# A change to a kernel

A Trainium2 kernel in raw Bass. Each change is traced through the code before it is run; then its result is given, and at the end why.

## The inputs

From the reference program:

~~~python
kernel_name = 'mk_prb_d2_jaxref_r8_1d0f7b'
~~~

The reference program's inputs, by name, type and shape:

~~~text
L0_attn_resid_pre: float32 [4, 256, 256]
L0_attn_W_Q: float32 [16, 256, 128]
L0_attn_W_K: float32 [16, 256, 128]
L0_attn_W_V: float32 [16, 256, 128]
L0_attn_W_O: float32 [16, 128, 256]
L0_attn_b_Q: float32 [16, 128]
L0_attn_b_K: float32 [16, 128]
L0_attn_b_V: float32 [16, 128]
L0_attn_b_O: float32 [256]
L0_ffn_w12: float32 [8, 256, 256]
L0_ffn_w3: float32 [8, 256, 128]
L0_ffn_router_w: float32 [8, 256]
L0_ffn_expert_bias: float32 [8]
L0_ffn_sw1: float32 [1024, 256]
L0_ffn_sw2: float32 [1024, 256]
L0_ffn_sw3: float32 [256, 1024]
L1_attn_W_qkv: float32 [8192, 256]
L1_attn_W_z: float32 [4096, 256]
L1_attn_W_b: float32 [32, 256]
L1_attn_W_a: float32 [32, 256]
L1_attn_conv_w: float32 [8192, 1, 4]
L1_attn_dt_bias: float32 [32]
L1_attn_A_log: float32 [32]
L1_attn_norm_w: float32 [128]
L1_attn_W_out: float32 [256, 4096]
L1_ffn_gate_w: float32 [256, 8]
L1_ffn_up_w: float32 [256, 1024]
L1_ffn_down_w: float32 [1024, 256]
L1_ffn_expert_weight: float32 [256, 256]
L1_ffn_ln_gamma: float32 [256]
L1_ffn_ln_beta: float32 [256]
~~~

## The kernel

This version passes the check below. Parts that the changes do not touch are left out, as marked.

~~~python
from contextlib import ExitStack
import numpy as np
import concourse.bass as bass
from concourse import mybir
F32 = mybir.dt.float32
BF16 = mybir.dt.bfloat16
I32 = mybir.dt.int32
ALU = mybir.AluOpType
ACT = mybir.ActivationFunctionType
X = mybir.AxisListType.X
P = 128
B, S, D = 4, 256, 256
T = B * S
NT = T // P
KT = D // P
HALF = T // 2
HEADS = 16
EXPERTS = 8
SCALE = 1.0 / float(np.sqrt(128.0))
# ... lines 20 to 22 left out
LEVELS = (2, 4, 8, 16, 32, 64)
# ... lines 24 to 34 left out
def layer0_phase(nc, x, xnT, acc, tables, cols_of, a, norm_w, comb_dram, psum, cleared):
    with ExitStack() as ctx:
# ... lines 37 to 78 left out
        front = ("st agg var std_ready rstd_ready xn turned copied copied_odd logits_ready exp_ready step comb_ready comb_turned "
                 "rows_ready ones_ready ones_stored rows_stored bias_done").split()
# ... lines 81 to 87 left out
        names = ("qk_ready", "v_ready", "gu_ready", "s_ready", "tr_ready", "pv_ready", "o_ready",
                 "rope_done", "rot_done", "v_done", "th_done", "gate_done", "h_done", "hc_done", "masked",
                 "max_done", "nb_done", "ab_done", "e_done", "w_done", "sum_done", "sume_done", "rs_done",
                 "wn_done", "wT_done", "z_done", "acc_done")
# ... lines 92 to 103 left out
        LAST = HEADS - 1
        def loop(engine, body):
# ... lines 106 to 110 left out
            body(HEADS // 2 - 1, 0, LAST - 1)
            body(HEADS // 2 - 1, 1, LAST)
        def after(j, slot, i):
            return None if isinstance(i, int) and i == LAST else (j + slot, 1 - slot, i + 1)
        OUT_BANK = (4, 5, 0, 1)
        @block.sync
        def _(sp):
# ... lines 118 to 144 left out
            sp.wait_ge(s["acc_done"], LAST * 4)
            for sem in (*fr.values(), *x_in, ident_in, tables_in, router_in, acc_in):
                sp.sem_clear(sem)
                cleared.append(sem.num)
        @block.tensor
        def _(pe):
# ... lines 151 to 155 left out
            def scores(i, b):
                pe.wait_ge(s["rot_done"], i * 4 + 3 + b // 2)
                if b < 2:
                    need(pe, s["acc_done"], (i - 1) * 4 + b + 1)
                else:
                    pe.wait_ge(s["masked"], i * 4 + b - 1)
                ps = psum[4 + b % 2]
                q, k = qT[:, 0, b * S:(b + 1) * S], qT[:, 1, b * S:(b + 1) * S]
                pe.matmul(ps[:, 0:2 * P], q[:, P:2 * P], k, start=True, stop=True)
                pe.matmul(ps[:, 2 * P:3 * P], q[:, 0:P], k[:, 0:P], start=True, stop=True).then_inc(s["s_ready"], 1)
# ... lines 166 to 189 left out
            def out(slot, i, n, nxt):
# ... lines 191 to 196 left out
                ps = psum[OUT_BANK[n]]
                for q in range(2):
                    t = 2 * n + q
                    pe.matmul(ps[:, q * D:(q + 1) * D], zT[:, t * P:(t + 1) * P], wide(slot, 0), start=True, stop=False)
                    last = pe.matmul(ps[:, q * D:(q + 1) * D], hidc[:, t * P:(t + 1) * P], wide(slot, 1),
# ... lines 202 to 206 left out
            def body(j, slot, i):
# ... lines 208 to 222 left out
                need(pe, s["acc_done"], i * 4)
# ... lines 224 to 266 left out
        def _(dve):
# ... lines 268 to 312 left out
            def add_out(i, n):
                dve.wait_ge(s["o_ready"], i * 4 + n + 1)
                need(dve, s["acc_done"], (i - 1) * 4 + n + 1)
# ... lines 316 to 318 left out
                dve.tensor_tensor(pair, pair, psum[OUT_BANK[n]][:, :].rearrange("p (q d) -> p q d", q=2),
                                  ALU.add).then_inc(s["acc_done"], 1)
            def body(j, slot, i):
# ... lines 322 to 338 left out
                if nxt:
                    nj, ns, ni = nxt
                    dve.wait_ge(w_ready[ns], nj * 32 + 32)
                    for n in range(4):
                        rope_tile(ns, ni, n)
# ... lines 344 to 430 left out
        def _(act):
            def tanh_half(i, h):
                act.wait_ge(s["gu_ready"], i * 2 + h + 1)
                act.activation(gate_th[:, h, :], psum[2 * h][:, :], ACT.Tanh, scale=0.5).then_inc(s["th_done"], 1)
            def exps(i, b):
# ... lines 436 to 440 left out
                act.activation(ex[:, b, 0:2 * P], ab[:, b, 0:2 * P], ACT.Exp, bias=nb[:, b, 0:1], scale=SCALE)
                act.activation(ex[:, b, 2 * P:3 * P], ab[:, b, 2 * P:3 * P], ACT.Exp, bias=nb[:, b, 1:2],
                               scale=SCALE).then_inc(s["e_done"], 1)
            def norm(i, b):
                act.wait_ge(s["rs_done"], i * 4 + b + 1)
                act.activation(wn[:, b, 0:2 * P], wts[:, b, 0:2 * P], ACT.Copy, scale=rsum[:, b, 0:1])
                act.activation(wn[:, b, 2 * P:3 * P], wts[:, b, 2 * P:3 * P], ACT.Copy,
                               scale=rsum[:, b, 1:2]).then_inc(s["wn_done"], 1)
            def turned(i, b):
                act.wait_ge(s["tr_ready"], i * 4 + b + 1)
                act.activation(wT[:, b % 2, :], psum[6][:, 0:3 * P], ACT.Copy).then_inc(s["wT_done"], 1)
            def copy_z(i, h):
                act.wait_ge(s["pv_ready"], i * 2 + h + 1)
                act.activation(zT[:, h * HALF:(h + 1) * HALF], psum[7][:, :], ACT.Copy).then_inc(s["z_done"], 1)
# ... lines 455 to 474 left out
            for h in range(2):
                act.wait_ge(fr["turned"], 2 * h + 1)
                act.activation(xnT[:, 0, h * HALF:(h + 1) * HALF], psum[4 + 2 * h][:, :], ACT.Copy).then_inc(fr["copied"], 1)
            act.wait_ge(fr["logits_ready"], 1)
            act.activation(r["den"][:, :, :], psum[7][:, 0:NT * EXPERTS].rearrange("p (t e) -> p t e", t=NT),
                           ACT.Exp, scale=-1.0).then_inc(fr["exp_ready"], 1)
            loop(act, body)
def layer1_phase(nc, xnT, acc, y, ident, tabs, a, norm_w, g_dram, psum, cleared):
    with ExitStack() as ctx:
# ... lines 484 to 488 left out
        pre = [m.sb(f"d_pre{k}", [P, B, S + 3]) for k in range(2)]
        sil = [m.sb(f"d_sil{c}", [P, B, S]) for c in range(4)]
# ... lines 491 to 527 left out
            we = e.sb("f_we", [P, KT, D])
            pos = e.sb("f_pos", [P, 2, HALF])
            hid = e.sb("f_hid", [P, 2, T])
            logits = e.sb("f_logits", [P, NT, EXPERTS])
            best = e.sb("f_best", [P, NT, EXPERTS])
            gain = e.sb("f_gain", [P, NT])
        f_y = [yT[v][:, :].rearrange("p (t d) -> p t d", d=D) for v in range(2)]
        UNITS = 8
        qk = [m.sb(f"d_qk{b}", [P, 3, P]) for b in range(B)]
        N = [m.sb(f"d_N{v}", [P, B, 3, P]) for v in range(2)]
        Nb = [m.sb(f"d_Nb{v}", [P, B, 2, P], BF16) for v in range(2)]
        V = [m.sb(f"d_V{v}", [P, B, 2, P]) for v in range(2)]
        Rb = [m.sb(f"d_Rb{v}", [P, B, P], BF16) for v in range(2)]
        Tm = [m.sb(f"d_T{v}", [P, 8, P], BF16) for v in range(2)]
        TT = [m.sb(f"d_TT{v}", [P, 8, P], BF16) for v in range(2)]
        Wv = [m.sb(f"d_W{v}", [P, B, 2, P]) for v in range(2)]
        Nh = [m.sb(f"d_Nh{v}", [P, B, 2, P], BF16) for v in range(2)]
        Nm = [m.sb(f"d_Nm{v}", [P, B, 2, P], BF16) for v in range(2)]
        Nl = Nb
        W0b = [m.sb(f"d_W0b{v}", [P, B, P], BF16) for v in range(2)]
        dWb = [m.sb(f"d_dWb{v}", [P, B, P], BF16) for v in range(2)]
        ysq = [Wv[v][:, :, :, :].rearrange("p b c d -> p (b c) d") for v in range(2)]
        early_names = ("n_st n_agg n_var n_std n_rstd n_xn n_turned n_copied n_copied_odd g_raw g_abs g_exp g_log g_bexp g_blog g_ones g_soft "
                       "g_sums g_turned g_stored g_neg g_ready b_ready up_ready pos_done hid_done down_done best_done gain_done "
                       "logits_done shared_done moe_ready fy_done f_st f_agg f_var f_std f_rstd unit_done gam_done bet_done added "
                       "ident_done first_done").split()
        ev = {n: m.sem(f"e_{n}") for n in early_names}
        fw_in = [m.sem(f"e_fw_in{k}") for k in range(4)]
        c_in = m.sem("e_c_in")
        c_late = m.sem("e_c_late")
        names = ("proj_ready z_ready ssq_ready vt_ready kk_ready t1_ready x_ready x_seen tn_ready ttn_ready "
# ... lines 559 to 565 stand in the diff
        wo_in = [m.sem(f"d_wo_in{k}") for k in range(2)]
        def cols(slot, o, n):
            return w[slot][:, o:o + n]
        OZ, OC = 4 * KT * P, 4 * KT * P + KT * 2 * P
        def left(a, lv):
            return a.rearrange("p n (g two w) -> p n two g w", two=2, w=lv)[:, :, 0]
        def right(a, lv):
            return a.rearrange("p n (g two w) -> p n two g w", two=2, w=lv)[:, :, 1]
        LAST = HEADS - 1
        OUT_BANK = (2, 3, 0, 1)
        def loop(engine, body, begun=0):
            for i in range(begun, HEADS):
                body(i // 2, i % 2, i)
        def after(j, slot, i):
            return None if isinstance(i, int) and i == LAST else (j + slot, 1 - slot, i + 1)
        w_dram = a["w1"]
        block = ctx.enter_context(nc.Block())
        @block.sync
        def _(sp):
            def body(j, slot, i):
                need(sp, s["z_ready"], (i - 1) * 4)
                if not (isinstance(i, int) and i == 0):
                    sp.dma_start(w[slot][:, :], w_dram[bass.ds(i, 1), :, 0:W1]).then_inc(w_in[slot], 16)
                need(sp, s["y_done"], (i - 1) * 4)
                for v in range(2):
                    row = g_dram[bass.ds(i * 2 + v, 1), :].rearrange("o (b t) -> o b t", b=B)
                    sp.dma_start(dec[slot][v][:, :, 0:2, :].rearrange("p b c t -> p b (c t)"),
                                 row.partition_broadcast(P)).then_inc(dec_in[slot], 16)
                    sp.dma_start(dec[slot][v][:, :, 2, :], row[:, :, P:S].partition_broadcast(P)).then_inc(dec_in[slot], 16)
                need(sp, s["out_ready"], (i - 1) * 4)
                sp.dma_start(wo[slot][:, :, :], w_dram[bass.ds(i, 1), :, W1:W1 + 2 * D].rearrange("o p (v d) -> o p v d", v=2)
                             ).then_inc(wo_in[slot], 16)
            def unit_weights(u):
                need(sp, ev["down_done"], u - 3)
                sp.dma_start(fw[u % 4][:, :], a["w2"][u]).then_inc(fw_in[u % 4], 16)
            for dst, src in ((wa[:, :, :], a["wa"]), (wbg[:, :, :], a["wbg"]), (gcols[:, :], a["gate_cols"])):
                sp.dma_start(dst, src).then_inc(c_in, 16)
            sp.dma_start(w[0][:, :], w_dram[0, :, 0:W1]).then_inc(w_in[0], 16)
            for u in range(4):
                unit_weights(u)
            for dst, src in ((we[:, :, :], a["expert_w"]), (gamma[:, :], a["ln_gamma"].unsqueeze(0).partition_broadcast(P)),
                             (beta[:, :], a["ln_beta"].unsqueeze(0).partition_broadcast(P))):
                sp.dma_start(dst, src).then_inc(c_late, 16)
            sp.wait_ge(ev["g_sums"], B)
            sp.dma_start(g_dram, G[:, :]).then_inc(ev["g_stored"], 16)
            sp.wait_ge(ev["g_stored"], 16)
            body(0, 0, 0)
            for u in range(4, UNITS):
                unit_weights(u)
            loop(sp, body, 1)
        @block.tensor
        def _(pe):
            def project(slot, i, c, h, parts=(0, 1)):
                bank = (2 * c + h) % 4
                if 0 not in parts:
                    pass
                elif c < 2:
                    need(pe, s["sz_done"], (i - 1) * 4 + bank + 1)
                else:
                    pe.wait_ge(s["pre_done"], i * 8 + bank + 1)
                    if c == 2:
                        need(pe, s["yt_done"], (i - 2) * 4 + bank + 1)
                    else:
                        need(pe, s["acc_done"], (i - 2) * 4 + h + 1)
                for k in parts:
                    last = pe.matmul(psum[bank][:, :], cols(slot, (c * KT + k) * P, P),
                                     xnT[:, k, h * HALF:(h + 1) * HALF], start=(k == 0), stop=(k == KT - 1))
                if 1 in parts:
                    last.then_inc(s["proj_ready"], 1)
            def project_z(slot, i, n, parts=(0, 1)):
                if 0 not in parts:
                    pass
                elif n < 2:
                    pe.wait_ge(s["pre_done"], i * 8 + 5 + n)
                    need(pe, s["acc_done"], (i - 2) * 4 + 3 + n)
                elif n == 2:
                    pe.wait_ge(s["kss_done"], i * 3 + 3)
                else:
                    pe.wait_ge(s["kss_done"], i * 3 + 2)
                if isinstance(i, int) and i == 0 and n >= 2:
                    pe.wait_ge(ev["fy_done"], 2 * n + 2)
                for q in parts:
                    t = 2 * n + q
                    for k in range(KT):
                        last = pe.matmul(psum[n][:, q * 2 * P:(q + 1) * 2 * P], xnT[:, k, t * P:(t + 1) * P],
                                         cols(slot, OZ + k * 2 * P, 2 * P), start=(k == 0), stop=(k == KT - 1))
                if 1 in parts:
                    last.then_inc(s["z_ready"], 1)
            def norms(i, c, h):
                pe.wait_ge(s["sq_done"], i * 2 + c + 1)
                pe.wait_ge(s["pre_done"], i * 8 + 7 + c)
                for t in range(4 * h, 4 * h + 4):
                    last = pe.matmul(psum[2 + c][:, t * 64:(t + 1) * 64], sq[c][:, t * P:(t + 1) * P], onesf[:, 0:64],
                                     start=True, stop=True)
                if h:
                    last.then_inc(s["ssq_ready"], 1)
            def turn_v(i):
                if isinstance(i, int) and i == 0:
                    pe.wait_ge(ev["shared_done"], 4)
                for v in range(2):
                    pe.wait_ge(s["sil_done"], i * 4 + 3 + v)
                    vf = sil[2 + v][:, :, :].rearrange("p b t -> p (b t)")
                    for h in range(2):
                        need(pe, s["y_done"], (i - 1) * 4 + 2 * v + h + 1)
# ... lines 670 to 673 left out
            def products(i, b):
# ... lines 675 to 680 left out
                kb, qb = (sil[c][:, b, :] for c in (1, 0))
# ... lines 682 to 685 left out
            def invert(i, fill, after_turn):
# ... lines 687 to 718 left out
                for li in range(len(LEVELS)):
# ... lines 720 to 722 left out
                    for f in fill[li][0]:
# ... lines 724 to 726 left out
                    for f in fill[li][1]:
                        f()
                grow(len(LEVELS) - 1, 1)
            def apply(i, v, c, a):
# ... lines 731 to 736 left out
                if k == 0:
                    pe.wait_ge(s["tt_done"], i * 12 + 11 + v)
                    pe.wait_ge(s["vb_done"], i * 4 + 2 * v + 1)
                elif k == 3:
                    pe.wait_ge(s["r2b_done"], i * 2 + v + 1)
                else:
                    pe.wait_ge(s["r_done"], i * 10 + 2 * (3 * c + a - 1) + v + 1)
# ... lines 744 to 747 left out
            def residual(i, v, c, a):
                if a == 0:
                    pe.wait_ge(s["w0_done"], i * 4 + 2 * c + v + 1)
                    pe.wait_ge(s["nm_done"], i * 2 + v + 1)
                    parts = ((Nh, W0b), (Nm, W0b))
                else:
                    pe.wait_ge(s["nl_done"], i * 2 + v + 1)
                    pe.wait_ge(s[f"dw_done{v}"], i * 2 + c + 1)
                    parts = ((Nl, W0b), (Nh, dWb), (Nm, dWb))
                for n, (coef, vec) in enumerate(parts):
                    for b in range(B):
                        last = pe.matmul(psum[5 + 2 * v][:, b * P:(b + 1) * P], coef[v][:, b, c, :], vec[v][:, b, :],
                                         start=(a == 0 and n == 0 and b == 0), stop=(a == 1 and n == 2), skip_group_check=True)
                last.then_inc(s["resid_ready"], 1)
            def link(i, v):
                pe.wait_ge(s[f"wup_done{v}"], i * 2 + 1)
                for b in range(B):
                    last = pe.matmul(psum[5 + 2 * v][:, b * P:(b + 1) * P], N[v][:, b, 1, :], Wv[v][:, b, 0, :],
                                     start=True, stop=True)
                last.then_inc(s["resid_ready"], 1)
            def outputs(i, slot, v, h):
                pe.wait_ge(s[f"wup_done{v}"], i * 2 + 2)
                pe.wait_ge(s["p_done"], i * 8 + 8)
                bank = 4 + 2 * v + h
                g = dec[slot][v]
                for q in range(2):
                    b = 2 * h + q
                    o = q * 2 * P
                    pe.matmul(psum[bank][:, o:o + P], g[:, b, 0, :], Wv[v][:, b, 0, :], start=True, stop=True)
                    pe.matmul(psum[bank][:, o + P:o + 2 * P], g[:, b, 1, :], Wv[v][:, b, 0, :], start=True, stop=False)
                    last = pe.matmul(psum[bank][:, o + P:o + 2 * P], g[:, b, 2, :], Wv[v][:, b, 1, :],
                                     start=False, stop=True)
                last.then_inc(s["o_ready"], 1)
            def turn_y(i, v, bank_read, count):
                pe.wait_ge(s["ysc_done"], i * 2 + v + 1)
                for h in range(2):
                    pe.wait_ge(bank_read, count + 2 * v + h + 1)
                    for q in range(4):
                        t = 4 * h + q
                        last = pe.transpose(psum[2 * v + h][:, q * P:(q + 1) * P], y[:, t, v * P:(v + 1) * P], ident)
                    last.then_inc(s["yt_ready"], 1)
            def project_out(j, slot, i, n, nxt=None):
                pe.wait_ge(wo_in[slot], j * 16 + 16)
                pe.wait_ge(s["yt_done"], i * 4 + 4)
                if n >= 2 and nxt:
                    pe.wait_ge(s["pre_done"], nxt[2] * 8 + 4 + n - 1)
                for q in range(2):
                    t = 2 * n + q
                    for v in range(2):
                        last = pe.matmul(psum[OUT_BANK[n]][:, q * D:(q + 1) * D], yT[v][:, t * P:(t + 1) * P],
                                         wo[slot][:, v, :], start=(v == 0), stop=(v == 1))
                last.then_inc(s["out_ready"], 1)
            def body(j, slot, i):
                nxt = after(j, slot, i)
                turn_v(i)
                project_z(slot, i, 2)
                pe.wait_ge(s["sil_done"], i * 4 + 2)
                products(i, 0)
                products(i, 1)
                project_z(slot, i, 3)
                products(i, 2)
                products(i, 3)
                fill = [([], []) for _ in LEVELS]
                after_turn = ([], [])
                if not (isinstance(i, int) and i == 0):
                    before = (j - 1 + slot, 1 - slot, i - 1)
                    read = (s["pre_done"], (i + 1) * 8) if nxt else (s["sz_done"], i * 4)
                    for v, (li, half) in enumerate(((1, 1), (2, 0))):
                        fill[li][half].append(lambda v=v: turn_y(i - 1, v, *read))
                    for n, (li, half) in enumerate(((3, 1), (4, 0), (4, 1), (5, 0))):
                        fill[li][half].append(lambda n=n: project_out(*before, n, nxt))
                between, inner, closing = ([[] for _ in range(6)] for _ in range(3))
                if nxt:
# ... lines 821 to 826 left out
                    after_turn[0].append(part(1, 0, 0))
                    fill[0][0].append(part(1, 0, 1))
                    fill[0][1].append(part(1, 1, 0))
                    fill[1][0].append(part(1, 1, 1))
                    for c, h, li, half in ((2, 0, 2, 1), (2, 1, 3, 0), (3, 0, 5, 1)):
                        fill[li][half].append(p(c, h))
# ... lines 833 to 839 left out
                invert(i, fill, after_turn)
# ... lines 841 to 860 left out
            def first_project(c, h):
                need(pe, s["pre_done"], 2 * (c - 1) + h + 1)
                for k in range(KT):
                    last = pe.matmul(psum[2 + h][:, :], cols(0, (c * KT + k) * P, P),
                                     xnT[:, k, h * HALF:(h + 1) * HALF], start=(k == 0), stop=(k == KT - 1))
                last.then_inc(s["proj_ready"], 1)
# ... lines 867 to 939 left out
                down(u - 1)
            down(UNITS - 1)
            for n in range(4):
                if n == 0:
                    pe.wait_ge(c_late, 48)
                if n < 2:
                    pe.wait_ge(ev["pos_done"], UNITS * 2 - 1 + n)
                else:
                    pe.wait_ge(s["kss_done"], 3)
                    pe.wait_ge(s["pre_done"], 8)
                for r in range(2):
                    t = 2 * n + r
                    for k in range(KT):
                        last = pe.matmul(psum[n][:, r * D:(r + 1) * D], xnT[:, k, t * P:(t + 1) * P], we[:, k, :],
                                         start=(k == 0), stop=(k == KT - 1))
                last.then_inc(ev["moe_ready"], 1)
            for n in range(2):
                pe.wait_ge(ev["fy_done"], 2 * n + 2)
                project_z(0, 0, n)
            loop(pe, body)
            pe.wait_ge(s["acc_done"], LAST * 4)
            for v in range(2):
                turn_y(LAST, v, s["acc_done"], (LAST - 1) * 4)
            for n in range(4):
                project_out(HEADS // 2 - 1, 1, LAST, n)
        @block.scalar
        def _(act):
            def conv_in(slot, i, c, halves=(0, 1), banks=(0, 1, 2, 3)):
                for h in halves:
                    act.wait_ge(s["proj_ready"], i * 8 + 2 * c + h + 1)
# ... lines 970 to 976 stand in the diff
                f = sil[c][:, :, :]
                act.activation(f, f, ACT.Silu).then_inc(s["sil_done"], 1)
            def square(i, c):
                act.wait_ge(s["sil_done"], i * 4 + c + 1)
                act.activation(sq[c][:, :], sil[c][:, :, :].rearrange("p b t -> p (b t)"), ACT.Square).then_inc(s["sq_done"], 1)
            def key_norm(i):
                act.wait_ge(s["kss_done"], i * 3 + 1)
                need(act, s["vb_done"], i * 4)
                act.activation(knorm[:, :], kss[:, :], ACT.Sqrt).then_inc(s["knorm_done"], 1)
            def silu_z(i, n):
                act.wait_ge(s["z_ready"], i * 4 + n + 1)
                need(act, s["y_done"], i * 4)
                act.activation(gated[n // 2][:, (n % 2) * 2:(n % 2) * 2 + 2, :],
                               psum[n][:, :].rearrange("p (q d) -> p q d", q=2), ACT.Silu).then_inc(s["sz_done"], 1)
            def copy_v(i, v):
                for h in range(2):
                    act.wait_ge(s["vt_ready"], i * 4 + 2 * v + h + 1)
                    act.activation(V[v][:, 2 * h:2 * h + 2, :, :],
                                   psum[4 + 2 * v + h][:, :].rearrange("p (b c d) -> p b c d", b=2, c=2),
                                   ACT.Copy).then_inc(s["v_done"], 1)
            def decays(i, slot, v, b):
                g = dec[slot][v]
                for c, (lo, hi) in enumerate(((0, 2), (2, 3))):
                    last = act.activation(g[:, b, lo:hi, :], g[:, b, lo:hi, :], ACT.Exp,
                                          bias=gcol[slot][:, 2 * b + c, v:v + 1])
                last.then_inc(s["gam_done"], 1)
            def copy_qk(i, b):
                act.wait_ge(s["kk_ready"], i * 4 + b + 1)
                need(act, s["p_done"], (i - 1) * 8 + 2 * b + 2)
                act.wait_ge(s["krec_done"], i * 2 + 1)
                ps = psum[5 + 2 * (b % 2)][:, 0:3 * P].rearrange("p (c t) -> p c t", c=3)
                act.activation(qk[b][:, 0:2, :], ps[:, 0:2, :], ACT.Copy, scale=krec[:, 2 * b:2 * b + 1])
                act.activation(qk[b][:, 2, :], ps[:, 2, :], ACT.Copy,
                               scale=krec[:, 2 * b + 1:2 * b + 2]).then_inc(s["qk_done"], 1)
            def invert(i, fill, start=()):
                for f in start:
                    f()
                for v in range(2):
                    act.wait_ge(s["n_done"], i * 8 + 7 + v)
                    act.activation(Nb[v][:, :, :, :], N[v][:, :, 0:3:2, :], ACT.Copy).then_inc(s["nb_done"], 1)
                    act.wait_ge(s["t1_ready"], i * 2 + v + 1)
                    act.activation(Tm[v][:, :, :], psum[5 + 2 * v][:, :].bitcast(BF16).rearrange("p (n t) -> p n t", n=8),
                                   ACT.Copy).then_inc(s["t_done"], 1)
                for li, lv in enumerate(LEVELS):
                    for v in range(2):
                        for f in fill[li][v]:
                            f()
                        if lv != LEVELS[-1]:
                            act.wait_ge(s["tn_ready"], i * 10 + 2 * li + v + 1)
                            act.activation(left(Tm[v][:, :, :], lv).rearrange("p n g w -> p (n g) w"),
                                           psum[5 + 2 * v][:, :].rearrange("p (a w) -> p a w", w=lv),
                                           ACT.Copy).then_inc(s["t_done"], 1)
                        act.wait_ge(s["ttn_ready"], i * 12 + 2 * li + v + 1)
                        act.activation(right(TT[v][:, :, :], lv).rearrange("p n g w -> p (n g) w"),
                                       psum[4 + 2 * v][:, :].rearrange("p (a w) -> p a w", w=lv),
                                       ACT.Copy).then_inc(s["tt_done"], 1)
            def high(i, v):
                act.wait_ge(s["diag_done"], i * 2 + v + 1)
                act.activation(Nh[v][:, :, :, :], N[v][:, :, 0:3:2, :], ACT.Copy).then_inc(s["nh_done"], 1)
            def first_w(i, v, c):
                act.wait_ge(s["apply_ready"], i * 12 + 6 * c + v + 1)
                act.activation(W0b[v][:, :, :], psum[4 + 2 * v][:, :].rearrange("p (b d) -> p b d", b=B),
                               ACT.Copy).then_inc(s["w0_done"], 1)
            def change(i, c):
                act.wait_ge(s["apply_ready"], i * 12 + 6 * c + 3)
                act.activation(dWb[0][:, :, :], psum[4][:, :].rearrange("p (b d) -> p b d", b=B),
                               ACT.Copy).then_inc(s["dw_done0"], 1)
            def update(i, c):
                act.wait_ge(s["apply_ready"], i * 12 + 6 * c + 5)
                act.activation(Wv[0][:, :, c, :], psum[4][:, :].rearrange("p (b d) -> p b d", b=B),
                               ACT.Copy).then_inc(s["wup_done0"], 1)
            def round_r2(i, v):
                act.wait_ge(s["r_done"], i * 10 + 4 + v + 1)
                act.activation(Rb[v][:, :, :], V[v][:, :, 1, :], ACT.Copy).then_inc(s["r2b_done"], 1)
            def square_y(i, v):
                act.wait_ge(s["y_done"], i * 4 + 2 * v + 2)
                act.activation(ysq[v], y[:, :, v * P:(v + 1) * P], ACT.Square).then_inc(s["ysq_done"], 1)
            def root_y(i):
                act.wait_ge(s["yssm_done"], i + 1)
                act.activation(yss[:, :, :], yss[:, :, :], ACT.Sqrt).then_inc(s["ystd_done"], 1)
            def copy_y(i, v):
                if i == 0:
                    act.wait_ge(ev["added"], v + 1)
                for h in range(2):
                    act.wait_ge(s["yt_ready"], i * 4 + 2 * v + h + 1)
                    act.activation(yT[v][:, h * HALF:(h + 1) * HALF], psum[2 * v + h][:, :], ACT.Copy,
                                   scale=norm_w).then_inc(s["yt_done"], 1)
            def batch_decays(i, slot, b):
                act.wait_ge(s["mask_done"], i * 2 + 2)
                act.wait_ge(s["col_done"], i + 1)
                for v in range(2):
                    decays(i, slot, v, b)
            def body(j, slot, i):
# ... lines 1070 to 1091 left out
                fill = [([], []) for _ in LEVELS]
                if nxt:
                    _, ns, ni = nxt
                    for c, h, li, half in ((0, 1, 0, 1), (1, 0, 1, 0), (1, 1, 1, 1), (2, 0, 3, 0), (2, 1, 3, 1)):
                        fill[li][half].append(lambda c=c, h=h: conv_in(ns, ni, c, (h,)))
                if not first:
                    for v, (li, h) in enumerate(((2, 0), (2, 1))):
                        fill[li][h].append(lambda v=v: copy_y(i - 1, v))
                for v in range(2):
                    fill[4][v].append(lambda v=v: high(i, v))
                if nxt:
                    fill[5][0].append(lambda: silu(ni, 0))
                    fill[5][1].append(lambda: silu(ni, 1))
                invert(i, fill, [lambda: conv_in(ns, ni, 0, (0,))] if nxt else ())
                for v in range(2):
                    first_w(i, v, 0)
                if nxt:
                    silu(ni, 2)
                    conv_in(ns, ni, 3, (0,))
                change(i, 0)
                if nxt:
                    conv_in(ns, ni, 3, (1,))
                    square(ni, 0)
                    square(ni, 1)
                update(i, 0)
                if nxt:
                    batch_decays(ni, ns, 0)
# ... lines 1119 to 1123 left out
                if nxt:
                    batch_decays(ni, ns, 1)
                update(i, 1)
                if nxt:
                    batch_decays(ni, ns, 2)
                    batch_decays(ni, ns, 3)
                    silu(ni, 3)
# ... lines 1131 to 1138 left out
            for k in (0, 2):
                act.wait_ge(ev["n_turned"], k + 1)
                act.activation(xnT[:, k % KT, (k // KT) * HALF:(k // KT + 1) * HALF], psum[k][:, :],
                               ACT.Copy).then_inc(ev["n_copied"], 1)
# ... lines 1143 to 1147 left out
            act.activation(ex[:, :], ex[:, :], ACT.Exp, scale=-1.0).then_inc(ev["g_exp"], 1)
# ... lines 1149 to 1151 left out
            act.activation(nlb[:, :, :], bg[:, :, 0:VH], ACT.Exp, scale=-1.0).then_inc(ev["g_bexp"], 1)
# ... lines 1153 to 1164 left out
            relu(2)
            conv_in(0, 0, 3, banks=twice)
            square(0, 0)
            relu(3)
            silu(0, 2)
            square(0, 1)
            relu(4)
            silu(0, 3)
            relu(5)
            relu(6)
            for b in range(2):
                batch_decays(0, 0, b)
            relu(7)
            for b in range(2, B):
                batch_decays(0, 0, b)
            act.wait_ge(ev["down_done"], UNITS)
            for n in range(4):
                act.activation(f_y[n // 2][:, 2 * (n % 2):2 * (n % 2) + 2, :], psum[4 + n][:, :].rearrange("p (q d) -> p q d", q=2),
                               ACT.Copy).then_inc(ev["shared_done"], 1)
            loop(act, body)
            for v in range(2):
                square_y(LAST, v)
            root_y(LAST)
            for v in range(2):
                copy_y(LAST, v)
        @block.vector
        def _(dve):
            def conv(slot, i, c, steps=(0, 1, 2)):
                for n in steps:
                    tap = 2 - n
                    if n:
# ... lines 1196 to 1203 stand in the diff
                dve.tensor_scalar(kss[:, :], psum[3][:, 0:HALF:64], 1e-24, None, ALU.max).then_inc(s["kss_done"], 1)
                dve.tensor_scalar(nkss[:, :], psum[3][:, 0:HALF:64], 1e-24, -1.0, ALU.max, ALU.mult).then_inc(s["kss_done"], 1)
                dve.tensor_scalar(qeps[slot][:, :], psum[2][:, 0:HALF:64], 1e-24, 1e-6, ALU.max, ALU.mult).then_inc(s["kss_done"], 1)
                dve.wait_ge(s["kss_done"], i * 3 + 1)
                need(dve, s["qk_done"], i * 4)
                dve.reciprocal(krec[:, :], kss[:, :]).then_inc(s["krec_done"], 1)
                dve.wait_ge(s["kss_done"], i * 3 + 2)
                dve.reciprocal(nkrec[:, :], nkss[:, :]).then_inc(s["krec_done"], 1)
            def matrices(i, slot, b):
                dve.wait_ge(s["kk_ready"], i * 4 + b + 1)
                dve.wait_ge(s["krec_done"], i * 2 + 2)
                ps = psum[4 + 2 * (b % 2)][:, 0:3 * P].rearrange("p (c t) -> p c t", c=3)
                for v in range(2):
                    dve.wait_ge(s["gam_done"], i * 8 + 2 * b + v + 1)
                    g = dec[slot][v]
                    dve.scalar_tensor_tensor(N[v][:, b, 0:2, :], ps[:, 0:2, :], nkrec[:, 2 * b:2 * b + 1], g[:, b, 0:2, :],
                                             ALU.mult, ALU.mult)
                    dve.scalar_tensor_tensor(N[v][:, b, 2, :], ps[:, 2, :], nkrec[:, 2 * b + 1:2 * b + 2], g[:, b, 2, :],
                                             ALU.mult, ALU.mult).then_inc(s["n_done"], 1)
            def invert(i, fill, begin):
                if isinstance(i, int) and i == 0:
                    dve.wait_ge(ev["ident_done"], 1 + 2 * len(LEVELS))
                for v in range(2):
                    dve.wait_ge(s["n_done"], i * 8 + 7 + v)
                    dve.wait_ge(s["plain_done"], i * 2 + v + 1)
                    dve.sem_inc(s["x_seen"])
                    odd = TT[v][:, :, 1::2].rearrange("p (b c) t -> p b c t", c=2)
                    pair = tabs["pair"].bitcast(I32)[:, 1::2]
                    dve.copy_predicated(odd, pair.unsqueeze(1).unsqueeze(1).broadcast_to([P, B, 2, P // 2]),
                                        N[v][:, :, 0:3:2, 1::2]).then_inc(s["tt1_done"], 1)
                for f in begin:
                    f()
                for li, lv in enumerate(LEVELS):
                    for v in range(2):
# ... lines 1238 to 1243 left out
                        for f in fill[li][v]:
# ... lines 1245 to 1247 left out
            def left_over(i, v, c, a):
                k = 2 * c + a + (1 if c else 0)
                dve.wait_ge(s["resid_ready"], i * 10 + 2 * k + v + 1)
                if c == 0 and a == 0:
                    dve.wait_ge(s["vb_done"], i * 4 + 2 * v + 2)
                dve.tensor_tensor(Rb[v][:, :, :], V[v][:, :, c, :], psum[5 + 2 * v][:, :].rearrange("p (b d) -> p b d", b=B),
                                  ALU.add).then_inc(s["r_done"], 1)
            def change(i, c):
                dve.wait_ge(s["apply_ready"], i * 12 + 6 * c + 4)
                dve.tensor_copy(dWb[1][:, :, :], psum[6][:, :].rearrange("p (b d) -> p b d", b=B)).then_inc(s["dw_done1"], 1)
            def update(i, c):
                dve.wait_ge(s["apply_ready"], i * 12 + 6 * c + 6)
                dve.tensor_copy(Wv[1][:, :, c, :], psum[6][:, :].rearrange("p (b d) -> p b d", b=B)).then_inc(s["wup_done1"], 1)
            def columns(j, slot, i):
                need(dve, s["gam_done"], (i - 1) * 8)
                dve.tensor_scalar(gcol[slot][:, :, :], col_g[:, :, bass.ds(i * 2, 2)], 1.0, None,
                                  ALU.mult).then_inc(s["col_done"], 1)
                dve.wait_ge(w_in[slot], j * 16 + 16)
            def add_out(i, n):
                dve.wait_ge(s["out_ready"], i * 4 + n + 1)
                need(dve, s["acc_done"], (i - 1) * 4 + n + 1)
# ... lines 1269 to 1271 left out
                dve.tensor_tensor(a, a, psum[OUT_BANK[n]][:, :].rearrange("p (q d) -> p q d", q=2),
                                  ALU.add).then_inc(s["acc_done"], 1)
            def gate_o(i, v, h):
# ... lines 1275 to 1277 left out
                dve.tensor_tensor(y[:, 4 * h:4 * h + 4, v * P:(v + 1) * P], gated[h][:, :, v * P:(v + 1) * P],
                                  psum[4 + 2 * v + h][:, :].rearrange("p (q d) -> p q d", q=4),
                                  ALU.mult).then_inc(s["y_done"], 1)
            def sum_y(i, v):
                dve.wait_ge(s["ysq_done"], i * 2 + v + 1)
                dve.tensor_reduce(yss[:, v, :], ysq[v], X, ALU.add).then_inc(s["yss_done"], 1)
            def mean_y(slot, i):
                dve.wait_ge(s["yss_done"], i * 2 + 2)
                dve.scalar_tensor_tensor(yss[:, :, :], yss[:, :, :], 1.0 / P, qeps[slot][:, :].unsqueeze(1).broadcast_to([P, 2, NT]),
                                         ALU.mult, ALU.add).then_inc(s["yssm_done"], 1)
# ... lines 1288 to 1290 left out
            def link(i, v):
                dve.wait_ge(s["resid_ready"], i * 10 + 4 + v + 1)
                v1 = V[v][:, :, 1, :]
                dve.tensor_tensor(v1, v1, psum[5 + 2 * v][:, :].rearrange("p (b d) -> p b d", b=B),
                                  ALU.add).then_inc(s["r_done"], 1)
# ... lines 1296 to 1303 left out
                dve.tensor_scalar(f_std[:, :], f_mv[:, :, 1], 1e-5, None, ALU.add).then_inc(ev["f_var"], 1)
            def f_inverse():
                dve.wait_ge(ev["f_std"], 1)
                dve.reciprocal(f_rstd[:, :], f_std[:, :]).then_inc(ev["f_rstd"], 1)
            def f_scale(tiles):
                dve.wait_ge(ev["f_rstd"], 1)
                for t in tiles:
                    f = f_y[t // 4][:, t % 4, :]
                    dve.tensor_scalar(f, f, f_mv[:, t, 0:1], f_rstd[:, t:t + 1], ALU.subtract,
                                      ALU.mult).then_inc(ev["unit_done"], 1)
            def body(j, slot, i):
                nxt = after(j, slot, i)
                dve.wait_ge(s["col_done"], i + 1)
                first = isinstance(i, int) and i == 0
                if first:
                    f_moments()
                else:
                    sum_y(i - 1, 0)
                matrices(i, slot, 0)
                matrices(i, slot, 1)
                if not first:
                    sum_y(i - 1, 1)
                    mean_y(1 - slot, i - 1)
                matrices(i, slot, 2)
                matrices(i, slot, 3)
                fill = [([], []) for _ in LEVELS]
                mid, end = [[] for _ in range(6)], [[] for _ in range(6)]
                begin = []
                if not first:
                    begin.append(lambda: inverse_y(i - 1))
                if nxt:
# ... lines 1335 to 1340 stand in the diff
                    fill[4][0].append(cv(2, 0))
                if not first:
                    for n, at in enumerate((fill[4][1], fill[5][0], fill[5][1], end[1])):
                        at.append(lambda n=n: add_out(i - 1, n))
                if nxt:
                    fill[4][1].append(cv(2, 1))
                    fill[5][1].insert(0, cv(2, 2))
                    end[3] = [lambda: guard(ns, ni)]
                if first:
                    begin.append(f_inverse)
                    for n, (li, h) in enumerate(((4, 0), (4, 1), (5, 0), (5, 1))):
                        fill[li][h].append(lambda n=n: f_scale((2 * n, 2 * n + 1)))
                invert(i, fill, begin)
                for c in range(2):
                    for a in range(3):
                        k = 3 * c + a
                        if a == 1:
                            change(i, c)
                        elif a == 2:
                            update(i, c)
                        for f in mid[k]:
                            f()
                        if a < 2:
                            for v in range(2):
                                left_over(i, v, c, a)
                        elif c == 0:
                            for v in range(2):
                                link(i, v)
                        for f in end[k]:
                            f()
# ... lines 1371 to 1455 left out
            for v in range(2):
                sum_y(LAST, v)
            mean_y(LAST % 2, LAST)
            inverse_y(LAST)
            for n in range(4):
                add_out(LAST, n)
        @block.gpsimd
        def _(pool):
            def mask(j, slot, i, v):
# ... lines 1465 to 1468 left out
                last.then_inc(s["mask_done"], 1)
            def conv(slot, i, c, steps):
                part = N[0][:, :, 0:3:2, :]
                for n in steps:
                    tap = 2 - n
                    pool.wait_ge(s["conv_step"], i * 12 + 3 * c + n)
                    if n == 0:
                        pool.wait_ge(s["nl_done"], i * 2)
                        pool.wait_ge(s["pre_done"], i * 8 + 2 * c + 2)
                    shifted = pre[c % 2][:, :, tap:tap + S].rearrange("p b (c t) -> p b c t", c=2)
                    pool.tensor_scalar(part, shifted, cols(slot, OC + 4 * c + tap, 1), None, ALU.mult).then_inc(s["tap_done"], 1)
                    pool.wait_ge(s["tap_done"], (i - 1) * 3 + n + 1)
                    f = sil[c][:, :, :].rearrange("p b (c t) -> p b c t", c=2)
                    pool.tensor_tensor(f, f, part, ALU.add).then_inc(s["conv_step"], 1)
            def scale_y(i, v):
                pool.wait_ge(s["yrs_done"], i + 1)
                yv = y[:, :, v * P:(v + 1) * P]
                pool.tensor_tensor(yv, yv, yrs[:, v, :].unsqueeze(2).broadcast_to([P, NT, P]), ALU.mult).then_inc(s["ysc_done"], 1)
# ... lines 1487 to 1492 left out
            def diagonal(i, v):
                pool.wait_ge(s["nb_done"], i * 2 + v + 1)
                pool.wait_ge(s["tt1_done"], i * 2 + v + 1)
                for c in (0, 2):
                    n = N[v][:, :, c, :]
                    last = pool.affine_select(n, n, pattern=[[0, B], [-1, P]], base=0, channel_multiplier=1,
                                              compare_op=ALU.not_equal, fill=-1.0)
                last.then_inc(s["diag_done"], 1)
            def middle(i, v):
                pool.wait_ge(s["nh_done"], i * 2 + v + 1)
                rest = N[v][:, :, 0:3:2, :]
                pool.tensor_tensor(rest, rest, Nh[v][:, :, :, :], ALU.subtract).then_inc(s["mid_done"], 1)
                pool.wait_ge(s["mid_done"], i * 2 + v + 1)
                pool.tensor_copy(Nm[v][:, :, :, :], rest).then_inc(s["nm_done"], 1)
            def lowest(i, v):
                pool.wait_ge(s["nm_done"], i * 2 + v + 1)
                pool.wait_ge(s["x_ready"], i * 12 + 2 * len(LEVELS) - 2 + v + 1)
                pool.tensor_tensor(Nl[v][:, :, :, :], N[v][:, :, 0:3:2, :], Nm[v][:, :, :, :],
                                   ALU.subtract).then_inc(s["nl_done"], 1)
            def body(j, slot, i):
# ... lines 1513 to 1521 left out
                scale = knorm[:, :].rearrange("p (b c) -> p b c", c=2).unsqueeze(3).broadcast_to([P, B, 2, P])
                for v in range(2):
                    pool.wait_ge(s["v_done"], i * 4 + 2 * v + 2)
                    pool.tensor_tensor(Rb[v][:, :, :], V[v][:, :, 0, :], scale[:, :, 0, :], ALU.mult).then_inc(s["vb_done"], 1)
                    pool.wait_ge(s["vb_done"], i * 4 + 2 * v + 1)
                    pool.tensor_tensor(V[v][:, :, :, :], V[v][:, :, :, :], scale, ALU.mult).then_inc(s["vb_done"], 1)
# ... lines 1528 to 1552 left out
            pool.memset(pre[0][:, :, 0:3], 0.0)
            pool.memset(pre[1][:, :, 0:3], 0.0).then_inc(ev["first_done"], 1)
# ... lines 1555 to 1562 left out
            for v in range(2):
                scale_y(LAST, v)
# ... lines 1565 to 1583 left out
        psum = [ctx.enter_context(nc.psum_tensor(f"bank{k}", [P, HALF], F32)) for k in range(8)]
# ... lines 1585 to 1615 left out
def _spans():
    at, out = 0, []
    for name, a in tables().items():
        out.append((name, (at, at + a.shape[1])))
# ... lines 1620 to 1622 left out
def lay_out(i):
# ... lines 1624 to 1627 left out
    for h in range(HEADS):
# ... lines 1629 to 1634 left out
        w0.append(np.concatenate([kt(i["L0_attn_W_Q"][h][:, half]), kt(i["L0_attn_W_K"][h][:, half]),
# ... lines 1636 to 1639 left out
    for h in range(HEADS):
        ch = [np.arange(o * P, (o + 1) * P) for o in (h, HEADS + h, 2 * HEADS + 2 * h, 2 * HEADS + 2 * h + 1)]
        v = slice(2 * h * P, (2 * h + 2) * P)
        w1.append(np.concatenate([kt(qkv[c].T) for c in ch] + [kt(z[v].T)] + [i["L1_attn_conv_w"][c, 0, :] for c in ch]
# ... lines 1644 to 1668 left out
~~~

## The check

Each version is built for the chip and then run in the instruction-level simulator with its race detector on. The run must end, and the outputs must be finite and agree with the reference within bounds. A version can fail by a data race, a semaphore race, a deadlock, NaN or inf, wrong values, a read of memory that it has not written, or a refusal by the build. The simulator fills memory that was never written with NaN and refuses most reads of bytes that still belong to an earlier tile.

## Change 1, to the kernel above

~~~diff
--- before.py
+++ after.py
@@ -559,7 +559,7 @@
                  "apply_ready resid_ready o_ready yt_ready out_ready pre_done sq_done knorm_done "
                  "v_done qk_done gam_done nb_done t_done tt_done w0_done r2b_done ysq_done ystd_done yrs_done yt_done "
                  "conv_step sil_done kss_done krec_done n_done p_done plain_done tt1_done xp_done sz_done "
-                 "r_done wup_done0 wup_done1 dw_done0 dw_done1 mid_done nh_done nm_done nl_done tap_done y_done yss_done yssm_done acc_done col_done mask_done diag_done vb_done ysc_done").split()
+                 "r_done wup_done0 wup_done1 dw_done0 dw_done1 mid_done nh_done nm_done nl_done tap_done tapped y_done yss_done yssm_done acc_done col_done mask_done diag_done vb_done ysc_done").split()
         s = {n: m.sem(f"d_{n}") for n in names}
         w_in = [m.sem(f"d_w_in{k}") for k in range(2)]
         dec_in = [m.sem(f"d_dec_in{k}") for k in range(2)]
@@ -970,7 +970,13 @@
                     ps = psum[banks[(2 * c + h) % 4]][:, :].rearrange("p (b t) -> p b t", b=2)
                     if h == 0:
                         need(act, s["conv_step"], i * 12 + 3 * (c - 1))
-                    act.activation(sil[c][:, 2 * h:2 * h + 2, :], ps, ACT.Copy, scale=cols(slot, OC + 4 * c + 3, 1))
+                    tap = act.activation(sil[c][:, 2 * h:2 * h + 2, :], ps, ACT.Copy, scale=cols(slot, OC + 4 * c + 3, 1))
+                    if c == 0 and h == 0:
+                        tap.then_inc(s["tapped"], 1)
+                    if c == 0 and h == 0 and i:
+                        continue
+                    if c == 0 and h == 1 and i:
+                        act.wait_ge(s["pre_done"], i * 8 + 1)
                     act.activation(pre[c % 2][:, 2 * h:2 * h + 2, 3:], ps, ACT.Copy).then_inc(s["pre_done"], 1)
             def silu(i, c):
                 act.wait_ge(s["conv_step"], i * 12 + 3 * c + 3)
@@ -1196,8 +1202,15 @@
                         dve.wait_ge(s["conv_step"], i * 12 + 3 * c + n)
                     else:
                         dve.wait_ge(s["pre_done"], i * 8 + 2 * c + 2)
+                        if c == 0:
+                            dve.wait_ge(s["tapped"], i + 1)
                     dve.scalar_tensor_tensor(sil[c][:, :, :], pre[c % 2][:, :, tap:tap + S], cols(slot, OC + 4 * c + tap, 1),
                                              sil[c][:, :, :], ALU.mult, ALU.add).then_inc(s["conv_step"], 1)
+            def plain_in(i):
+                dve.wait_ge(s["tapped"], i + 1)
+                dve.wait_ge(s["conv_step"], i * 12)
+                dve.tensor_copy(pre[0][:, 0:2, 3:],
+                                psum[0][:, :].rearrange("p (b t) -> p b t", b=2)).then_inc(s["pre_done"], 1)
             def guard(slot, i):
                 dve.wait_ge(s["ssq_ready"], i * 2 + 2)
                 need(dve, s["knorm_done"], i)
@@ -1335,6 +1348,7 @@
                     nj, ns, ni = nxt
                     cv = lambda c, *steps: (lambda: conv(ns, ni, c, steps))
                     begin.append(lambda: columns(nj, ns, ni))
+                    begin.append(lambda: plain_in(ni))
                     for n, (li, h) in enumerate(((1, 0), (1, 1), (2, 0), (2, 1), (3, 0), (3, 1))):
                         fill[li][h].append(cv(n // 3, n % 3))
                 if nxt:
~~~

### Trace

**Step 1. The hunks.**
- Hunk 1 adds the semaphore `tapped` to the names list.
- Hunk 2, scalar `conv_in`: the scaled copy into `sil[0]` half 0 now increments `tapped`. For c=0, h=0 and i>0 the copy into `pre[0]` and its `pre_done` increment are skipped. For c=0, h=1 and i>0 a wait for `pre_done` at i*8+1 comes before the `pre[0]` copy.
- Hunk 3, vector `conv`: step 0 of c=0 also waits for `tapped` at i+1. The new `plain_in(i)` waits for `tapped` at i+1 and `conv_step` at i*12, copies PSUM bank 0 into `pre[0][:, 0:2, 3:]`, and increments `pre_done`.
- Hunk 4: `begin` of the vector `invert` gains `plain_in(ni)` after `columns`.

**Step 2. Counts.** `loop` runs i over `range(begun, HEADS)`, so i is a plain int and `and i` is false only for head 0. In head 0 ACT makes all 8 `pre_done` increments and one on `tapped`. Head 1 is prepared in body 0: ACT sets `tapped`=2, and `plain_in(1)` waits for 2 and raises `pre_done` from 8 to 9. ACT h=1 waits for 9 and makes 10; c=1..3 make 11..16. Head 8 goes from 64 to 65 by DVE, then to 72. Head 15 is prepared in body 14, from 120 to 121 and on to 128. Body 15 has `nxt` None, so no `plain_in(16)` exists, and ACT's start list is empty there too. The totals match.

**Step 3. Right bank and shape?** `project` uses `bank = (2 * c + h) % 4`, which is 0 for c=0, h=0. ACT reads `psum[banks[0]]`, and the body calls use the default banks. Head 0 goes through `first_project` in banks 2 and 3, but `plain_in` never serves head 0. Bank 0 holds 512 fp32 = 2 × 256. The target is [P, 2, 256], since `pre` is `[P, B, S + 3]`. The copy has one PSUM input and a 4-byte output in SBUF, which is legal for VectorE. The three guard columns are left alone, as before.

**Step 4. Can ACT and DVE read bank 0 together?** The Trainium skill's PSUM page counts even read against read in one bank and quadrant as a collision. `tap.then_inc(s["tapped"], 1)` is attached to the ACT read itself, and DVE waits for i+1. ACT's next `conv_in` read, h=1, is of bank 1, and waits for DVE's increment before its second copy. The pair is ordered.

**Step 5. Can PE overwrite bank 0 before DVE has read it?** In body i the next printed bank 0 write is `turn_y(i - 1, 0, ...)`, which waits for `pre_done` at (i+1)*8+1. That is exactly DVE's increment: 17 in body 1. In body 0 there is no `turn_y`, and `project(.., 2, 0)` waits for 8+0+1 = 9. The c=1 parts use banks 2 and 3. The old threshold now names the later of the two readers, and DVE's read follows ACT's through `tapped`. That closes PE's side.

**Step 6. Is `pre[0]` free when DVE writes it?** Its former readers are the c=0 and c=2 convolutions of head i-1. `dve.wait_ge(s["conv_step"], i * 12)` covers all 12 steps, whether DVE or Pool ran them. The former writer, ACT for c=2, was waited for by those steps through `pre_done`. Later, ACT's c=2 copy into the same half waits for `conv_step` at i*12+3, after conv c=0, which follows `plain_in`. Write after write is ordered.

**Step 7. Does conv c=0 read finished data?** The `sil[0]` half 0 write used to be followed by a `pre_done` increment on ACT. Its own signal is now `tapped`, and conv step 0 waits for it. `pre_done` at i*8+2 covers half 1, and by ACT's wait for i*8+1 also DVE's half 0. For head 0, `tapped`=1 comes from the same line.

**Step 8. Semaphore race on `pre_done`, now with two writers?** Could DVE's increment to 8i+1 come before ACT's to 8i? The first c=3 step of head i-1 waits for (i-1)*8+2*3+2 = 8i, in either engine's `conv`, and DVE then waits for `conv_step` at 12i. So ACT's eighth comes first. After it ACT holds back by `act.wait_ge(s["pre_done"], i * 8 + 1)`. Every value has a single possible incrementer. `tapped` has ACT alone. The 12i wait on `conv_step` sees no further increment in flight, since 12i+1 needs `pre_done` 8i+2.

**Step 9. Deadlock: does DVE now stall something ACT needs before `tapped`?** ACT runs the h=0 `conv_in` as the start of its `invert`, before its `nb_done` and `t_done` copies. It waits for `proj_ready` at ni*8+1, and its `conv_step` threshold belongs to the finished head. The exact place of PE's project(0, 0) and ACT's work ahead of `invert` are left out. PE's printed wait for it is `sz_done` at (ni-1)*4+1, from ACT's own `silu_z`. DVE's work after `begin` is the levels, and ACT's level copies come after the tap in its queue, so nothing printed makes the tap need them. `inverse_y` and `tt1_done` precede `plain_in` on DVE.

The `conv_step` value 12*ni is also already due. Body ni-1 begins with `turn_v` on `sil_done` for its c=2 and c=3, which `silu` gives only after those convolutions.

**Step 10. The opposite wait.** ACT's h=1 sits in fill (0, 1), behind the level 0, v=0 `ttn_ready` wait. It needs `plain_in`, which needs the earlier tap, `columns` and finished convolutions, and stands behind `inverse_y` and `tt1_done` on DVE. `columns` waits for `gam_done` at (ni-1)*8, decays of heads before ni-1, and a weight DMA. In body 0 `f_inverse` follows `plain_in`. It waits for `f_std`; no printed wait makes the tap depend on `f_rstd`. No cycle appears.

**Step 11. Resources.** The layer 1 lists printed hold about 115 semaphores with the new one, and layer 0's printed lists 46 plus a few arrays. Against the 256 on the core, of which some are reserved, this leaves room. No SBUF or PSUM tensor is added. The value copied is the same fp32 as ACT's Copy gave.

**Step 12. Weighing.** No fault follows from the printed lines. The riskiest access is DVE's new read of bank 0, next to ACT's read and PE's reuse. It is closed by `dve.wait_ge(s["tapped"], i + 1)` on one side, and by PE's waits for `pre_done` at i*8+1 on the other. The remaining doubt is the unseen order of PE's projection. The forecast is that the version passes.

Verdict before the run: it passes the check (chance of passing: 91 in 100).

### Result

The version passed the check. It also gave the right result on a Trainium2 chip.

## Why change 1 passed

A near version failed with a data race:

~~~text
PsumBankConflict: PSUM bank conflict (core 0): DVE READ(bank0) and the earlier Activation READ(bank0) both use PSUM bank 0, partitions 0-31, and nothing orders them: the earlier instruction is Activation instruction #603 and engine DVE is only synchronized with Activation instructions through #595.
Prior Instruction I-14317 : ACT Activation wait:S[d_conv_step]>=9 out=[dt.float32@d_sil0_set:[[1024, 128], [1, 512]]] in=[dt.float32@bank0_set:[[512, 128], [1, 512]], 0, dt.float32@d_w1_set+1539:[[1552, 128], [1, 1]], 0] func=ActivationFunctionType.Copy  update:S[d_tapped]++1
[cut]
~~~

From that version to this one (the hunks that bear on the fault; 3 others are left out):

~~~diff
--- before.py
+++ after.py
@@ -975,10 +972,10 @@
                         need(act, s["conv_step"], i * 12 + 3 * (c - 1))
                     tap = act.activation(sil[c][:, 2 * h:2 * h + 2, :], ps, ACT.Copy, scale=cols(slot, OC + 4 * c + 3, 1))
-                    if c == 0:
+                    if c == 0 and h == 0:
                         tap.then_inc(s["tapped"], 1)
-                    if c == 0 and i:
+                    if c == 0 and h == 0 and i:
                         continue
-                    if c == 1 and i and h == 0:
-                        act.wait_ge(s["pre_done"], i * 8 + 2)
+                    if c == 0 and h == 1 and i:
+                        act.wait_ge(s["pre_done"], i * 8 + 1)
                     act.activation(pre[c % 2][:, 2 * h:2 * h + 2, 3:], ps, ACT.Copy).then_inc(s["pre_done"], 1)
             def silu(i, c):
@@ -1207,12 +1204,12 @@
                         dve.wait_ge(s["pre_done"], i * 8 + 2 * c + 2)
                         if c == 0:
-                            dve.wait_ge(s["tapped"], i * 2 + 2)
+                            dve.wait_ge(s["tapped"], i + 1)
                     dve.scalar_tensor_tensor(sil[c][:, :, :], pre[c % 2][:, :, tap:tap + S], cols(slot, OC + 4 * c + tap, 1),
                                              sil[c][:, :, :], ALU.mult, ALU.add).then_inc(s["conv_step"], 1)
-            def plain_in(i, h):
-                dve.wait_ge(s["proj_ready"], i * 8 + h + 1)
+            def plain_in(i):
+                dve.wait_ge(s["tapped"], i + 1)
                 dve.wait_ge(s["conv_step"], i * 12)
-                dve.tensor_copy(pre[0][:, 2 * h:2 * h + 2, 3:],
-                                psum[h][:, :].rearrange("p (b t) -> p b t", b=2)).then_inc(s["pre_done"], 1)
+                dve.tensor_copy(pre[0][:, 0:2, 3:],
+                                psum[0][:, :].rearrange("p (b t) -> p b t", b=2)).then_inc(s["pre_done"], 1)
             def guard(slot, i):
                 dve.wait_ge(s["ssq_ready"], i * 2 + 2)
~~~

The riskiest place is the new vector read of bank 0, since ACT's scaled copy into `sil[0]` reads the same bank. `dve.wait_ge(s["tapped"], i + 1)` in `plain_in` keeps them apart. The increment sits on the ACT read itself, once per head, so 2 means head 1's read is complete.

The near version's `plain_in` waited only on `proj_ready` at i*8+h+1 and `conv_step` at i*12. The first says that PE has finished, and neither covers ACT's scaled read of bank 0. Its message names the ACT instruction: wait 9 = 1*12 + 3*(0-1), input bank 0, weight offset 1539 = 1536+3, update `d_tapped`. That is head 1, c=0, h=0. The vector read is likely `plain_in(1, 0)`; its text is cut. DVE knew ACT only through #595, and the read is #603.

The rule that read against read in one bank and quadrant needs an order comes from the message and from the Trainium skill's PSUM page.

PE's reuse of bank 0 is held by `pre_done`. That increment now follows both reads: 9 for `project(.., 2, 0)` in body 0, 17 for `turn_y(0, 0, ...)` in body 1. ACT holds its own next `pre_done` increment behind `i * 8 + 1`.

The trace in hindsight. The forecast was right. Step 4 decided it: it named read against read as a conflict and closed it with `tapped`. Step 5 closed PE's side. Recounted: `pre_done` 9 and 17; `conv_step` 12*ni reached through `silu` of c=3; 116 printed semaphores in layer 1 against "about 115", and 46 in layer 0. Steps 9 and 10 rested partly on left-out lines, namely where PE issues `project` for c=0, h=0 and what ACT does ahead of `invert`. The clean run settles that doubt: no deadlock. The run on the chip gave the right result too.

To carry over. When a second engine takes over one of two reads of a PSUM bank, check that it waits for the first reader's own completion and not only for the producing matmul, and that the bank's next writer waits for the later of the two readers.
